# A change to a kernel

A Trainium2 kernel in raw Bass. Each change is traced through the code before it is run; then its result is given, and at the end why.

## The inputs

From the reference program:

~~~python
kernel_name = 'mk_cond_seq_d4_seqx_r2_28f49e'
~~~

The reference program's inputs, by name, type and shape:

~~~text
x: float32 [8, 512, 512]
cond_2048: float32 [8, 1024]
cond_1024: float32 [8, 512]
mask_BxS_ik0: int32 [8, 512]
mask_BxSx1_fk1: float32 [8, 512, 1]
mask_BxS_ff1: float32 [8, 512]
L0_cond_norm_scale: float32 [512]
L0_cond_norm_bias: float32 [512]
L0_cond_Wq: float32 [512, 512]
L0_cond_bq: float32 [512]
L0_cond_Wk: float32 [512, 512]
L0_cond_bk: float32 [512]
L0_cond_Wv: float32 [512, 512]
L0_cond_bv: float32 [512]
L0_cond_film_emb_W: float32 [1024, 1024]
L0_cond_film_emb_b: float32 [1024]
L0_cond_film_norm_scale: float32 [512]
L0_cond_film_norm_bias: float32 [512]
L0_cond_film_out_W: float32 [512, 512]
L0_cond_film_out_b: float32 [512]
L1_cond_ln_w: float32 [512]
L1_cond_ln_b: float32 [512]
L1_cond_Wq: float32 [512, 512]
L1_cond_bq: float32 [512]
L1_cond_Wk: float32 [512, 512]
L1_cond_bk: float32 [512]
L1_cond_Wv: float32 [512, 512]
L1_cond_bv: float32 [512]
L1_cond_W_emb: float32 [1024, 1024]
L1_cond_b_emb: float32 [1024]
L1_cond_ln2_w: float32 [512]
L1_cond_ln2_b: float32 [512]
L1_cond_W_out: float32 [512, 512]
L1_cond_b_out: float32 [512]
L2_cond_norm_w: float32 [512]
L2_cond_norm_b: float32 [512]
L2_cond_q_w: float32 [512, 512]
L2_cond_q_b: float32 [512]
L2_cond_k_w: float32 [512, 512]
L2_cond_k_b: float32 [512]
L2_cond_v_w: float32 [512, 512]
L2_cond_v_b: float32 [512]
L2_cond_emb_w: float32 [1024, 1024]
L2_cond_emb_b: float32 [1024]
L2_cond_sb_norm_w: float32 [512]
L2_cond_sb_norm_b: float32 [512]
L2_cond_out_w: float32 [512, 512]
L2_cond_out_b: float32 [512]
L3_cond_norm1_g: float32 [512]
L3_cond_norm1_b: float32 [512]
L3_cond_norm2_g: float32 [512]
L3_cond_norm2_b: float32 [512]
L3_cond_Wx: float32 [1024, 512]
L3_cond_bx: float32 [1024]
L3_cond_Wz: float32 [1024, 512]
L3_cond_bz: float32 [1024]
L3_cond_Wf: float32 [512, 1024]
L3_cond_bf: float32 [512]
L3_cond_Wada: float32 [1536, 1024]
L3_cond_bada: float32 [1536]
L3_cond_Wc1: float32 [1024, 1024]
L3_cond_bc1: float32 [1024]
L3_cond_Wc2: float32 [1024, 1024]
L3_cond_bc2: float32 [1024]
L3_cond_Wdbc1: float32 [96, 1024]
L3_cond_Wdt1: float32 [1024, 64]
L3_cond_bdt1: float32 [1024]
L3_cond_Alog1: float32 [1024, 16]
L3_cond_Dp1: float32 [1024]
L3_cond_Wdbc2: float32 [96, 1024]
L3_cond_Wdt2: float32 [1024, 64]
L3_cond_bdt2: float32 [1024]
L3_cond_Alog2: float32 [1024, 16]
L3_cond_Dp2: float32 [1024]
~~~

## The kernel

This version passes the check below. Parts that the changes do not touch are left out, as marked.

~~~python
import concourse.bass as bass
from concourse import mybir
from contextlib import ExitStack
F32 = mybir.dt.float32
I32 = mybir.dt.int32
ALU = mybir.AluOpType
ACT = mybir.ActivationFunctionType
AX = mybir.AxisListType
P = 128
B = 8
T = 512
D = 512
# ... lines 13 to 15 left out
TT = T // P
DT = D // P
ET = E // P
EPS = 1e-5
NEG = -1.0e30
SP_CAP = 40.0
NW, NB, BQ, BK, FS, FH, N2W, N2B = range(8)
# ... lines 23 to 26 left out
        for name, n, engine in plan:
            self.first[name] = len(self.by)
            self.by += [engine] * n
        for engine in set(self.by):
            self.per[engine] = self.by.count(engine)
        self.n = len(self.by)
    def full(self, b, name, k=0):
        return (b + 1) * self.n + self.first[name] + k + 1
    def drained(self, b, name, k=0):
        at = self.first[name] + k
        engine = self.by[at]
        return engine, (b + 1) * self.per[engine] + self.by[: at + 1].count(engine)
    def before(self, b, name, k, ring):
        at = self.first[name] + k - ring
# ... lines 41 to 43 left out
        engine = self.by[at + self.n]
        return engine, b * self.per[engine] + self.by[: at + self.n + 1].count(engine)
def absent(stages, eng, semaphore, by, b, first, n=1):
    plan = stages.plan
    at = [i[0] for i in plan].index(first)
    count = lambda part: sum(k for _, k, engine in part if by in ("pe", engine))
    if not count(plan[at:at + n]):
        return
    before = (b + 1) * count(plan) + count(plan[:at])
# ... lines 53 to 55 left out
class LayerSemaphores:
    def __init__(self, nc):
        self.nc, self.held = nc, []
    def take(self, name):
        self.held.append(self.nc.alloc_semaphore(name=name))
        return self.held[-1]
# ... lines 62 to 67 left out
        sb = lambda n, s, t=F32: ctx.enter_context(nc.sbuf_tensor("pro_" + n, s, t))
        sem = lambda n: sems.take("pro_" + n)
        cond = sb("cond", [B, E])
        ident = sb("ident", [P, P])
        silu_t = sb("silu_t", [P, ET, B])
        w_mod = [sb(f"w_mod{i}", [P, ET, 512]) for i in range(2)]
        cols = sb("cols", [P, 3, 8 * DT])
# ... lines 75 to 79 left out
        rows = [sb(f"rows{i}", [B, 512]) for i in range(2)]
# ... lines 81 to 90 left out
        full, drained, mod_step, ada_ready = sem("full"), sem("drained"), sem("mod_step"), sem("ada_ready")
# ... lines 92 to 131 left out
            def _(act):
                act.wait_ge(loaded, 96)
                act.activation(cond[:, :], cond[:, :], ACT.Silu).then_inc(silu_ready, 1)
                for i in range(2 * ET):
                    act.wait_ge(tile_full, i + 1)
                    if i >= 2:
                        act.wait_ge(stored[i % 2], 16 * (i // 2))
                    act.activation(wz_tile[i % 2][:, :], banks[6 + i % 2][:, :], ACT.Copy).then_inc(tile_ready, 1)
# ... lines 140 to 163 left out
                def turn(i):
                    pe.wait_ge(fused_ready, i + 1)
                    if i >= 2:
                        pe.wait_ge(tile_ready, i - 1)
                    for k in range(DT):
                        last = pe.transpose(banks[6 + i % 2][:, k * P:(k + 1) * P],
                                            wz_all[i // ET][:, i % ET, k * P:(k + 1) * P], ident[:, :])
                    last.then_inc(tile_full, 1)
# ... lines 172 to 275 left out
def attention_layer(nc, sems, d, mod_all, banks, layer, x_in, x_out):
    H = (16, 8, 16)[layer]
    dh = D // H
# ... lines 279 to 289 left out
        return banks[(4 if name in ("V", "YT", "K", "Q") else 0) + k]
    pre = f"l{layer}_"
    HG = 4
    NG = H // HG
    UNITS = TT * H
    with ExitStack() as ctx:
        sb = lambda n, s, t=F32: ctx.enter_context(nc.sbuf_tensor(pre + n, s, t))
        sem = lambda n: sems.take(pre + n)
        w = [sb(f"w{i}", [P, DT, D]) for i in range(4)]
        cols = sb("cols", [P, 8 * DT])
        rows = sb("rows", [P, 3, D])
        ident = sb("ident", [P, P])
        block_mask = sb("block_mask", [P, P])
        minus_half = sb("minus_half", [P, TT])
        keep_in = sb("keep_in", [P, B * TT], I32 if layer == 0 else F32)
        keep = sb("keep", [P, B * TT])
        mask_in = [sb(f"mask_in{j}", [P, T], I32 if layer == 0 else F32) for j in range(2)]
        mask_add = sb("mask_add", [P, T])
        x = [sb(f"x{j}", [P, TT, D]) for j in range(2)]
        out = [sb(f"out{j}", [P, TT, D]) for j in range(2)]
        xn = sb("xn", [P, TT, D])
        xn_t = sb("xn_t", [P, DT, T])
        k_t = sb("k_t", [P, DT, T])
        v_tm = sb("v_tm", [P, TT, D])
        q_t = sb("q_t", [P, DT, T])
        stats = sb("stats", [P, TT, 6])
        mv = sb("mv", [P, TT, 2])
        rstd = sb("rstd", [P, TT])
        y_stats = sb("y_stats", [P, TT, 6])
        y_mv = sb("y_mv", [P, TT, 2])
        y_rstd = sb("y_rstd", [P, TT])
# ... lines 321 to 323 left out
        q_sum = sb("q_sum", [P, TT, H])
        if linear:
            k_tm, q_tm, y = (sb(n, [P, TT, D]) for n in ("k_tm", "q_tm", "y"))
            h_t = sb("h_t", [P, DT, T])
            attn = sb("attn", [P, DT, P])
        else:
            prob = sb("prob", [P, 2 * HG, T])
            prob_t = sb("prob_t", [P, 2, HG, TT, T])
            y_t = sb("y_t", [P, DT, T])
            y, h_t = prob[:, 0:TT, :], prob[:, TT:2 * TT, :]
            s_max = sb("s_max", [P, TT * H])
        const_loaded, const_ready, passed = sem("const_loaded"), sem("const_ready"), sem("passed")
        half_ready = sem("half_ready")
        w_ready = [sem(f"w_ready{i}") for i in range(4)]
        x_loaded = [sem(f"x_loaded{j}") for j in range(2)]
        mask_loaded = [sem(f"mask_loaded{j}") for j in range(2)]
        x_stored = [sem(f"x_stored{j}") for j in range(2)]
        psum_full = sem("psum_full")
        drained = {"act": sem("act_drained"), "dve": sem("dve_drained")}
        mask_ready, stats_ready, mv_ready = sem("mask_ready"), sem("stats_ready"), sem("mv_ready")
        var_ready, rstd_ready, xn_ready, xb_ready = sem("var_ready"), sem("rstd_ready"), sem("xn_ready"), sem("xb_ready")
# ... lines 345 to 347 left out
        q_sum_ready, v_ready, out_ready = sem("q_sum_ready"), sem("v_ready"), sem("out_ready")
        y_stats_ready, y_mv_ready, y_var_ready = sem("y_stats_ready"), sem("y_mv_ready"), sem("y_var_ready")
        y_rstd_ready, yn_ready = sem("y_rstd_ready"), sem("yn_ready")
        s_full, s_drained, p_ready = sem("s_full"), sem("s_drained"), sem("p_ready")
        pt_full, pt_ready, pv_done, y_drained = sem("pt_full"), sem("pt_ready"), sem("pv_done"), sem("y_drained")
# ... lines 353 to 366 left out
        def wait_drained(b, name, k):
            engine, count = st.drained(b, name, k)
            return drained[engine], count
# ... lines 370 to 393 left out
            def scores(g):
                quad, t = g // TT, g % TT
                for i in range(HG):
                    if g > 0:
                        pe.wait_ge(s_drained, b * UNITS + g * HG + i - HG + 1)
                    head = slice(dh * i, dh * (i + 1))
                    pe.matmul(banks[i][:, :], q_t[head, quad, t * P:(t + 1) * P], k_t[head, quad, :],
                              start=True, stop=True).then_inc(s_full, 1)
# ... lines 402 to 409 left out
            def values(quad):
                pe.wait_ge(pt_ready, b * UNITS + (quad + 1) * TT * HG)
                if quad >= 2:
                    pe.wait_ge(y_drained, b * DT + quad - 1)
                for m in range(TT):
                    for i in range(HG):
                        h = quad * HG + i
                        last = pe.matmul(banks[6 + quad % 2][dh * i:dh * (i + 1), :], v_tm[:, m, h * dh:(h + 1) * dh],
                                         prob_t[:, quad % 2, i, m, :], start=(m == 0), stop=(m == TT - 1))
                last.then_inc(pv_done, 1)
# ... lines 420 to 433 left out
            def exps(g):
                for i in range(HG):
                    u = g * HG + i
                    act.wait_ge(s_drained, b * UNITS + u + 1)
                    h = (g // TT) * HG + i
                    act.activation(prob[:, u % (2 * HG), :], prob[:, u % (2 * HG), :], ACT.Exp, scale=-1.0,
                                   bias=s_max[:, u:u + 1],
                                   accum_out=q_sum[:, g % TT, h:h + 1]).then_inc(p_ready, 1)
# ... lines 442 to 444 left out
            def scores(g):
                for i in range(HG):
                    u = g * HG + i
                    dve.wait_ge(s_full, b * UNITS + u + 1)
                    if u >= 2 * HG:
                        dve.wait_ge(pt_full, b * UNITS + u - 2 * HG + 1)
                    dve.sem_inc(passed, 1)
                    dve.tensor_tensor_reduce(out=prob[:, u % (2 * HG), :], in0=banks[i][:, :],
                                             in1=mask_add[:, :], op0=ALU.add, op1=ALU.min, scale=-1.0,
                                             scalar=3.0e38, accum_out=s_max[:, u:u + 1]).then_inc(s_drained, 1)
            def y_copy(quad):
                dve.wait_ge(pv_done, b * NG + quad + 1)
                dve.tensor_copy(y_t[:, quad, :], banks[6 + quad % 2][:, :]).then_inc(y_drained, 1)
# ... lines 458 to 481 left out
        with nc.Block() as block:
# ... lines 483 to 492 left out
                def load(b, j):
                    sp.dma_start(x[j][:, :, :], x_in[b].rearrange("(t p) n -> p t n", p=P)).then_inc(x_loaded[j], 16)
                    sp.dma_start(mask_in[j][:, :], d[f"mask{layer}"][b].broadcast_to([P, T])).then_inc(mask_loaded[j], 16)
# ... lines 496 to 523 left out
                def norms(b, pair, j):
                    pool.wait_ge(mv_ready, (b + 1) * TT)
                    pool.sem_inc(passed, 1)
                    pool.tensor_scalar(rstd[:, :], mv[:, :, 1], EPS, 0.0, ALU.add, ALU.add).then_inc(var_ready, 1)
                    pool.wait_ge(var_ready, b + 1)
                    pool.tensor_tensor(rstd[:, :], rstd[:, :], minus_half[:, :], ALU.pow).then_inc(rstd_ready, 1)
                    pool.wait_ge(x_stored[j], pair * 16 + 16)
                    pool.sem_inc(passed, 1)
                    pool.wait_ge(xn_ready, (b + 1) * TT)
                    pool.tensor_tensor(out[j][:, :, :], x[j][:, :, :],
                                       rows[:, 2, :].unsqueeze(1).broadcast_to([P, TT, D]), ALU.add
                                       ).then_inc(xb_ready, 1)
# ... lines 536 to 549 left out
                def drain(b, name, k, out, func, **kw):
                    act.wait_ge(psum_full, st.full(b, name, k))
                    act.activation(out, bank_of(name, k)[:, :], func, **kw).then_inc(drained["act"], 1)
# ... lines 553 to 671 left out
            def _(dve):
# ... lines 673 to 679 left out
                col = lambda v, k: cols[:, v * DT + k:v * DT + k + 1]
                def norm_stats(b, src, out, agg, stats_sem, agg_sem):
                    for t in range(TT):
                        dve.bn_stats(out[:, t, :], src[:, t, :]).then_inc(stats_sem, 1)
                    for t in range(TT):
                        dve.wait_ge(stats_sem, b * TT + t + 1)
                        dve.sem_inc(passed, 1)
                        dve.bn_aggr(agg[:, t, :], out[:, t, :]).then_inc(agg_sem, 1)
                def mask(b, pair, j):
                    dve.wait_ge(mask_loaded[j], pair * 16 + 16)
                    if layer == 0:
                        dve.tensor_scalar(mask_add[:, :], mask_in[j][:, :], 1.0, NEG, ALU.is_equal, ALU.mult
                                          ).then_inc(mask_ready, 1)
                    else:
                        dve.tensor_scalar(mask_add[:, :], mask_in[j][:, :], 1.0, 1.0e6, ALU.subtract, ALU.mult
                                          ).then_inc(mask_ready, 1)
                def norms(b, pair, j):
                    if linear:
                        mask(b, pair, j)
                    dve.wait_ge(x_loaded[j], pair * 16 + 16)
                    norm_stats(b, x[j], stats, mv, stats_ready, mv_ready)
                    dve.wait_ge(rstd_ready, b + 1)
                    if not isinstance(b, int) or b > 0:
                        dve.wait_ge(psum_full, st.full(b - 2, "T", DT - 1))
                    for t in range(TT):
                        dve.tensor_scalar(xn[:, t, :], x[j][:, t, :], mv[:, t, 0:1], rstd[:, t:t + 1],
                                          ALU.subtract, ALU.mult).then_inc(xn_ready, 1)
# ... lines 707 to 710 left out
                        dve.scalar_tensor_tensor(k_t[:, k, :], bank_of("K", k)[:, :], col(BK, k), mask_add[:, :],
                                                 ALU.add, ALU.add).then_inc(drained["dve"], 1)
# ... lines 713 to 720 left out
                        dve.tensor_tensor(q_tm[:, t, :], bank_of("Q", t)[:, :], rows[:, 0, :], ALU.add
                                          ).then_inc(drained["dve"], 1)
# ... lines 723 to 728 left out
                def body(b, pair, j, last):
# ... lines 730 to 743 left out
                        dve.tensor_tensor(v_tm[:, t, :], bank_of("V", t)[:, :], rows[:, 1, :], ALU.add
                                          ).then_inc(drained["dve"], 1)
# ... lines 746 to 748 left out
                    if linear:
# ... lines 750 to 754 left out
                        dve.wait_ge(q_sum_ready, 2 * b + 1)
                        dve.reciprocal(q_sum[:, :, :], q_sum[:, :, :]).then_inc(q_sum_ready, 1)
                        for g in range(DT):
                            dve.wait_ge(psum_full, st.full(b, "A", g))
                            if layer == 0:
                                ins = dve.tensor_tensor(attn[:, g, :], bank_of("A", g)[:, 0:P], block_mask[:, :],
                                                        ALU.mult)
                            else:
                                ins = dve.scalar_tensor_tensor(attn[:, g, :], bank_of("A", g)[:, 0:P],
                                                               k_sum[:, g:g + 1], block_mask[:, :], ALU.mult, ALU.mult)
                            ins.then_inc(drained["dve"], 1)
                        dve.wait_ge(q_sum_ready, 2 * b + 2)
                        for t in range(TT):
                            dve.wait_ge(psum_full, st.full(b, "Y", t))
                            dve.tensor_tensor(y[:, t, :].rearrange("p (h e) -> p h e", e=dh),
                                              bank_of("Y", t)[:, :].rearrange("p (h e) -> p h e", e=dh),
                                              q_sum[:, t, :].unsqueeze(2).broadcast_to([P, H, dh]), ALU.mult
                                              ).then_inc(drained["dve"], 1)
                        dve.wait_ge(*wait_drained(b, "Y", TT - 1))
                    else:
                        dve.wait_ge(mask_ready, b + 2)
                        attention_dve(dve, b)
                    norm_stats(b, y, y_stats, y_mv, y_stats_ready, y_mv_ready)
                    dve.wait_ge(y_rstd_ready, b + 1)
                    for t in range(TT):
                        dve.tensor_scalar(y[:, t, :], y[:, t, :], y_mv[:, t, 0:1], y_rstd[:, t:t + 1],
                                          ALU.subtract, ALU.mult).then_inc(yn_ready, 1)
                    if last:
                        absent(st, dve, drained["dve"], "dve", b, "T", 2)
                        absent(st, dve, drained["dve"], "dve", b, "Q", 1)
                    elif linear:
                        next_k(b)
                        next_q(b)
                    dve.wait_ge(xb_ready, b + 1)
                    for t in range(TT):
                        dve.wait_ge(psum_full, st.full(b, "O", t))
                        dve.tensor_tensor(out[j][:, t, :], bank_of("O", t)[:, :], out[j][:, t, :], ALU.add
                                          ).then_inc(drained["dve"], 1)
                    dve.wait_ge(*wait_drained(b, "O", TT - 1))
                    dve.sem_inc(out_ready, TT)
                first = [i[0] for i in plan].index("T")
                absent(st, dve, drained["dve"], "dve", -1, plan[0][0], first)
                norms(0, 0, 0)
                if linear:
                    next_k(-1)
# ... lines 800 to 805 stand in the diff
        sem = lambda n: sems.take("fr_" + n)
        two = range(2)
        ident = sb("ident", [P, P])
        wx = sb("wx", [P, DT, E])
        w_dbc = sb("w_dbc", [P, 2, DT, 96])
        b_bias = sb("b_bias", [P, 2, 96])
        c_bias = sb("c_bias", [R + N, 2])
        bf_row = sb("bf_row", [P, D])
        minus_half = sb("minus_half", [P, TT])
        x = [sb(f"x{j}", [P, TT, D]) for j in two]
        ada = [sb(f"ada{j}", [P, 3, D]) for j in two]
        xs = [sb(f"xs{j}", [P, TT, D]) for j in two]
        xn = [sb(f"xn{j}", [P, TT, D]) for j in two]
        resid = sb("resid", [P, TT, D])
        xn_t = [sb(f"xn_t{j}", [P, DT, T]) for j in two]
        mx = sb("mx", [P, ET, T])
        dbc = [sb(f"dbc{s}", [R + N, T]) for s in two]
        b_tm = sb("b_tm", [P, TT, 2, N])
        stats = sb("stats", [P, TT, 6])
        mv = sb("mv", [P, TT, 2])
        rstd = sb("rstd", [P, TT])
# ... lines 827 to 829 left out
        cols = mod_all["ssm_cols"]
        const_loaded, half_ready = sem("const_loaded"), sem("half_ready")
        x_loaded, ada_loaded = [sem(f"x_loaded{j}") for j in two], [sem(f"ada_loaded{j}") for j in two]
        stats_ready, mv_ready, var_ready, rstd_ready = sem("stats"), sem("mv"), sem("var"), sem("rstd")
        stats2_ready, mv2_ready, var2_ready, rstd2_ready = sem("stats2"), sem("mv2"), sem("var2"), sem("rstd2")
        norm_ready, scale_ready, xs_ready, xn_ready = sem("norm"), sem("scale"), sem("xs"), sem("xn")
# ... lines 836 to 840 left out
        with nc.Block() as block:
            @block.sync
            def _(sp):
                sp.dma_start(ident[:, :], d["ident"]).then_inc(const_loaded, 16)
                sp.dma_start(b_bias[:, :, :].rearrange("p s n -> p (s n)"), d["dbc_bias_d"].broadcast_to([P, 192])
                             ).then_inc(const_loaded, 16)
                for s in range(2):
                    sp.dma_start(c_bias[:, s:s + 1], d["dbc_bias_d"][:, s * 96:s * 96 + R + N].rearrange("o n -> n o")
                                 ).then_inc(const_loaded, 16)
                sp.dma_start(bf_row[:, :], d["bf_row"].broadcast_to([P, D])).then_inc(const_loaded, 16)
                sp.dma_start(w_dbc[:, :, :, :].rearrange("p s k n -> p (s k n)"), d["wdbc_d"]).then_inc(const_loaded, 16)
                def load(b):
                    sp.dma_start(x[b % 2][:, :, :], x_in[b].rearrange("(t p) n -> p t n", p=P)
                                 ).then_inc(x_loaded[b % 2], 16)
                    sp.dma_start(ada[b % 2][:, :, :].rearrange("p r n -> p (r n)"),
                                 d["ada_d"][b:b + 1, :].broadcast_to([P, 3 * D])).then_inc(ada_loaded[b % 2], 16)
# ... lines 857 to 885 left out
            def _(pool):
# ... lines 887 to 894 left out
                def residual(b):
                    rows = lambda row: row.unsqueeze(1).broadcast_to([P, TT, D])
# ... lines 897 to 912 left out
            def _(act):
                act.wait_ge(const_loaded, 7 * 16)
                for b in range(B):
                    for k in range(DT):
                        act.wait_ge(t_full, b * DT + k + 1)
                        if k == 0 and b >= 2:
                            act.wait_ge(xn_stored, (b - 1) * 16)
                        act.activation(xn_t[b % 2][:, k, :], banks[k % 2], ACT.Identity, scale=cols[:, G2 + k:G2 + k + 1],
                                       bias=cols[:, B2 + k:B2 + k + 1]).then_inc(t_drained, 1)
                    for m in range(ET):
                        act.wait_ge(mx_full, b * ET + m + 1)
                        if m == 0 and b >= 1:
                            act.wait_ge(mx_stored, b * 32)
                        act.activation(mx[:, m, :], banks[6 + m % 2], ACT.Silu, bias=cols[:, BX + m:BX + m + 1]
                                       ).then_inc(mx_ready, 1)
            @block.tensor
            def _(pe):
# ... lines 930 to 965 left out
            def _(dve):
# ... lines 967 to 1018 left out
def scan_layer(nc, sems, d, mod_all, wide, x_out):
# ... lines 1020 to 1026 left out
    with ExitStack() as ctx:
        sb = lambda n, s: ctx.enter_context(nc.sbuf_tensor("sc_" + n, s, F32))
        sem = lambda n: sems.take("sc_" + n)
        two = range(2)
        ident = sb("ident", [P, P])
# ... lines 1032 to 1039 left out
        xn_t = sb("xn_t", [P, DT, T])
# ... lines 1041 to 1058 left out
        cols, bzc = mod_all["ssm_cols"], mod_all["bzc"]
# ... lines 1060 to 1062 left out
        const_loaded, const_ready, cap_ready = sem("const_loaded"), sem("const_ready"), sem("cap_ready")
# ... lines 1064 to 1071 left out
        z_full, z_direct, du_ready, turned, du_t_ready = sem("z_full"), sem("z_direct"), sem("du_ready"), sem("turned"), sem("du_t_ready")
# ... lines 1073 to 1075 left out
        o_full, o_drained, out_ready = sem("o_full"), sem("o_drained"), sem("out_ready")
        with nc.Block() as block:
# ... lines 1078 to 1296 left out
            def _(pe):
# ... lines 1298 to 1324 left out
                def turn(slot):
                    pe.wait_ge(du_ready, slot + 1)
                    for k in range(4):
                        last = pe.transpose(s_bank[:, k * P:(k + 1) * P], du[:, k::4], ident[:, :])
                    last.then_inc(turned, 1)
                def inputs(chunk):
# ... lines 1331 to 1338 left out
                    for k in range(4):
                        for i in range(2):
                            rows = slice(i * 64, (i + 1) * 64)
# ... lines 1342 to 1348 left out
                def sums(quad, h):
# ... lines 1350 to 1354 left out
                    for i in range(2):
                        n = 2 * h + i
                        for g in range(2):
                            to = (g + i) % 2
                            ins = pe.matmul(acc[g][to * 64:(to + 1) * 64, :], half[g * 64:(g + 1) * 64, :],
# ... lines 1360 to 1411 left out
            def _(dve):
# ... lines 1413 to 1449 left out
                def scans(chunk):
                    slot, quad = chunk // 8, chunk // 2
                    s = slot // 8 % 2
                    order = slice(None, None, -1 if s else 1)
# ... lines 1454 to 1457 left out
                    for i in range(2):
                        step = chunk * 2 + i
                        dve.wait_ge(decay_ready, step + 1)
                        dve.tensor_tensor_scan(state[quad % STATES][:, step % 4, order], decay[step % DECAYS][:, order],
                                               pair[:, i, order], 0.0, ALU.mult, ALU.add).then_inc(scanned, 1)
# ... lines 1463 to 1480 left out
def program(nc, d, out):
    with ExitStack() as ctx:
        wide = [ctx.enter_context(nc.psum_tensor(f"wide{i}", [P, 1024], F32)) for i in range(4)]
        banks = [wide[i // 2][:, (i % 2) * 512:(i % 2 + 1) * 512] for i in range(8)]
        sb = lambda n, s: ctx.enter_context(nc.sbuf_tensor(n, s, F32))
        mod_all = {"gain": sb("gain", [P, 3, DT, B]), "shift": sb("shift", [P, 3, DT, B]),
                   "ssm_cols": sb("ssm_cols", [P, 72]), "bzc": sb("bzc", [P, 16])}
        d = dict(d)
        for name, shape in (("wz_tiles", [2 * ET, P, D]), ("wdbc_d", [P, 2 * DT * 96]), ("dbc_bias_d", [1, 192]),
                            ("ada_d", [B, 3 * D]), ("x1", [B, T, D]), ("x2", [B, T, D]), ("x3", [B, T, D]),
                            ("resid_d", [B, T, D]), ("xn_d", [B, P, DT * T]), ("mx_d", [B, ET, P, T]),
                            ("dlt_d", [B, 2, R, T]), ("c_d", [B, 2, N, T]), ("b_d", [B, T, 2 * N])):
            d[name] = nc.dram_tensor(name, shape, F32, kind="Internal").ap()
        cols_loaded = ctx.enter_context(nc.semaphore("cols_loaded"))
        with nc.Block() as block:
            @block.sync
            def _(sp):
                sp.dma_start(mod_all["ssm_cols"][:, :], d["ssm_cols"]).then_inc(cols_loaded, 16)
                sp.wait_ge(cols_loaded, 16)
        sems = LayerSemaphores(nc)
        prologue(nc, sems, d, mod_all, banks)
        sems.clear()
        attention_layer(nc, sems, d, mod_all, banks, 0, d["x"], d["x1"])
# ... lines 1504 to 1510 stand in the diff
        scan_layer(nc, sems, d, mod_all, wide, out)
def kernel(**inputs):
    import numpy as np
    import concourse.bacc as bacc
    from concourse.bass_utils import run_bass_kernel_spmd
    v = {k: np.asarray(a) for k, a in inputs.items()}
    col = lambda a: a.reshape(-1, P).T
    layers = [
        dict(n="L0_cond_", nw="norm_scale", nb="norm_bias", wq="Wq", wk="Wk", wv="Wv", wo="film_out_W", bq="bq",
             bk="bk", bv="bv", bo="film_out_b", mw="film_emb_W", mb="film_emb_b", n2w="film_norm_scale",
             n2b="film_norm_bias"),
        dict(n="L1_cond_", nw="ln_w", nb="ln_b", wq="Wq", wk="Wk", wv="Wv", wo="W_out", bq="bq", bk="bk", bv="bv",
             bo="b_out", mw="W_emb", mb="b_emb", n2w="ln2_w", n2b="ln2_b"),
        dict(n="L2_cond_", nw="norm_w", nb="norm_b", wq="q_w", wk="k_w", wv="v_w", wo="out_w", bq="q_b", bk="k_b",
             bv="v_b", bo="out_b", mw="emb_w", mb="emb_b", n2w="sb_norm_w", n2b="sb_norm_b"),
# ... lines 1526 to 1528 left out
    arrays = {
        "x": v["x"],
        "cond": v["cond_2048"],
        "ident": np.eye(P, dtype=np.float32),
        "block_masks": np.stack([np.kron(np.eye(P // w), np.ones((w, w))) for w in (32, 64)], 1).astype(np.float32),
        "att_w": np.stack([np.stack([g(l, k) for k in ("wq", "wk", "wv", "wo")]) for l in layers]),
        "mod_w": np.stack([g(l, "mw") for l in layers]),
        "att_cols": np.stack([np.concatenate([col(a) for a in (g(l, "nw"), g(l, "nb"), g(l, "bq"), g(l, "bk"),
                                                               g(l, "mb")[:D], g(l, "mb")[D:], g(l, "n2w"),
# ... lines 1538 to 1568 left out
~~~

## The check

Each version is built for the chip and then run in the instruction-level simulator with its race detector on. The run must end, and the outputs must be finite and agree with the reference within bounds. A version can fail by a data race, a semaphore race, a deadlock, NaN or inf, wrong values, a read of memory that it has not written, or a refusal by the build. The simulator fills memory that was never written with NaN and refuses most reads of bytes that still belong to an earlier tile.

## Change 1, to the kernel above

~~~diff
--- before.py
+++ after.py
@@ -800,6 +800,423 @@
                     next_q(-1)
                 absent(st, dve, drained["dve"], "dve", -1, "O", 1)
                 batches(dve, body)
+def softmax_layer(nc, sems, d, mod_all, banks, x_in, x_out):
+    layer, H = 2, 16
+    dh = D // H
+    HG = 4
+    GROUPS = (H // HG) * TT
+    STEPS = B * GROUPS
+    PT_RING = 2
+    ENGINE = {"YT": "dve", "T": "act", "K": "act", "TY": "act", "Q": "act", "O": "dve", "V": "dve"}
+    s_banks, t_banks, v_bank, f_bank = banks[0:4], banks[4:6], banks[6], banks[7]
+    order = [(name, 0, k) for name in ("T", "K", "Q", "V") for k in range(4)]
+    start, slots = len(order), {}
+    for b in range(B):
+        around = [("YT", b - 1), ("T", b + 1), ("K", b + 1), ("TY", b - 1), ("Q", b + 1), ("O", b - 1), ("V", b + 1)]
+        mine = [(name, c, k) for name, c in around for k in range(4)]
+        for i, part in enumerate(mine):
+            if 0 <= part[1] < B:
+                at = 2 + i * 2 * (GROUPS - 1) // len(mine)
+                slots.setdefault((b * GROUPS + at // 2, at % 2), []).append(part)
+                order.append(part)
+    order += [(name, B - 1, k) for name in ("YT", "TY", "O") for k in range(4)]
+    place = {part: i for i, part in enumerate(order)}
+    def full(name, b, k):
+        return place[name, b, k] + 1
+    def drained_count(at):
+        engine = ENGINE[order[at][0]]
+        return engine, sum(ENGINE[p[0]] == engine for p in order[:at + 1])
+    with ExitStack() as ctx:
+        sb = lambda n, s: ctx.enter_context(nc.sbuf_tensor("l2_" + n, s, F32))
+        sem = lambda n: sems.take("l2_" + n)
+        two = range(2)
+        w = [sb(f"w{i}", [P, DT, D]) for i in range(4)]
+        cols = sb("cols", [P, 8 * DT])
+        rows = sb("rows", [P, 2, D])
+        ident = sb("ident", [P, P])
+        minus_half = sb("minus_half", [P, TT])
+        keep = sb("keep", [P, B * TT])
+        mask_in = sb("mask_in", [P, T])
+        mask_add = [sb(f"mask_add{j}", [P, T]) for j in two]
+        x = sb("x", [P, TT, D])
+        out = [sb(f"out{j}", [P, TT, D]) for j in two]
+        xn = sb("xn", [P, TT, D])
+        xn_t = sb("xn_t", [P, DT, T])
+        k_t = [sb(f"k_t{j}", [P, DT, T]) for j in two]
+        q_t = [sb(f"q_t{j}", [P, DT, T]) for j in two]
+        v_tm = [sb(f"v_tm{j}", [P, TT, D]) for j in two]
+        prob = sb("prob", [P, 2 * HG, T])
+        prob_t = sb("prob_t", [P, PT_RING, HG, TT * P])
+        y_t = sb("y_t", [P, DT, T])
+        y = sb("y", [P, TT, D])
+        h_t = sb("h_t", [P, DT, T])
+        s_max = sb("s_max", [P, 2 * HG])
+        q_sum = [sb(f"q_sum{j}", [P, TT, H]) for j in two]
+        stats = sb("stats", [P, TT, 6])
+        mv = sb("mv", [P, TT, 2])
+        rstd = sb("rstd", [P, TT])
+        y_stats = sb("y_stats", [P, TT, 6])
+        y_mv = sb("y_mv", [P, TT, 2])
+        y_rstd = sb("y_rstd", [P, TT])
+        const_loaded, half_ready = sem("const_loaded"), sem("half_ready")
+        w_ready = [sem(f"w_ready{i}") for i in range(4)]
+        x_loaded, mask_loaded = sem("x_loaded"), sem("mask_loaded")
+        x_stored = [sem(f"x_stored{j}") for j in two]
+        f_full, drained = sem("f_full"), {"act": sem("f_act"), "dve": sem("f_dve")}
+        s_full, s_drained, p_ready, pt_full = sem("s_full"), sem("s_drained"), sem("p_ready"), sem("pt_full")
+        pt_ready = [sem("pt_dve"), sem("pt_act")]
+        pv_done, y_drained = sem("pv_done"), sem("y_drained")
+        mask_ready, stats_ready, mv_ready, var_ready = sem("mask_ready"), sem("stats"), sem("mv"), sem("var")
+        rstd_ready, xn_ready, xb_ready, v_ready = sem("rstd"), sem("xn"), sem("xb"), sem("v_ready")
+        y_stats_ready, y_mv_ready, y_var_ready = sem("y_stats"), sem("y_mv"), sem("y_var")
+        y_rstd_ready, yn_ready, q_sum_ready, out_ready = sem("y_rstd"), sem("yn"), sem("q_sum"), sem("out_ready")
+        def wait_drained(eng, name, b, k):
+            engine, count = drained_count(place[name, b, k])
+            eng.wait_ge(drained[engine], count)
+        with nc.Block() as block:
+            @block.sync
+            def _(sp):
+                sp.dma_start(cols[:, :], d["att_cols"][:, layer, :]).then_inc(const_loaded, 16)
+                sp.dma_start(rows[:, :, :].rearrange("p r n -> p (r n)"),
+                             d["att_rows"][layer:layer + 1, D:3 * D].broadcast_to([P, 2 * D])).then_inc(const_loaded, 16)
+                sp.dma_start(ident[:, :], d["ident"]).then_inc(const_loaded, 16)
+                sp.dma_start(keep[:, :], d["mask2_t"]).then_inc(const_loaded, 16)
+                def load(b):
+                    sp.dma_start(x[:, :, :], x_in[b].rearrange("(t p) n -> p t n", p=P)).then_inc(x_loaded, 16)
+                def load_mask(b):
+                    sp.dma_start(mask_in[:, :], d["mask2"][b].broadcast_to([P, T])).then_inc(mask_loaded, 16)
+                load(0)
+                load_mask(0)
+                for i in (1, 0, 2):
+                    sp.dma_start(w[i][:, :, :], d["att_w"][layer, i].rearrange("(k p) n -> p k n", p=P)
+                                 ).then_inc(w_ready[i], 16)
+                sp.wait_ge(xb_ready, 1)
+                load(1)
+                sp.dma_start(w[3][:, :, :], d["att_w"][layer, 3].rearrange("(k p) n -> p k n", p=P)
+                             ).then_inc(w_ready[3], 16)
+                for b in range(B):
+                    if b + 1 < B:
+                        sp.wait_ge(mask_ready, b + 1)
+                        load_mask(b + 1)
+                    if b >= 1:
+                        sp.wait_ge(out_ready, b * TT)
+                        sp.dma_start(x_out[b - 1].rearrange("(t p) n -> p t n", p=P), out[(b - 1) % 2][:, :, :]
+                                     ).then_inc(x_stored[(b - 1) % 2], 16)
+                    if b + 2 < B:
+                        sp.wait_ge(xb_ready, b + 2)
+                        load(b + 2)
+                sp.wait_ge(out_ready, B * TT)
+                sp.dma_start(x_out[B - 1].rearrange("(t p) n -> p t n", p=P), out[(B - 1) % 2][:, :, :]
+                             ).then_inc(x_stored[(B - 1) % 2], 16)
+                for j in range(2):
+                    sp.wait_ge(x_stored[j], B // 2 * 16)
+            @block.gpsimd
+            def _(pool):
+                pool.memset(minus_half[:, :], -0.5).then_inc(half_ready, 1)
+                pool.wait_ge(half_ready, 1)
+                pool.wait_ge(const_loaded, 4 * 16)
+                def norms(b):
+                    pool.wait_ge(mv_ready, (b + 1) * TT)
+                    pool.tensor_scalar(rstd[:, :], mv[:, :, 1], EPS, 0.0, ALU.add, ALU.add).then_inc(var_ready, 1)
+                    pool.wait_ge(var_ready, b + 1)
+                    pool.tensor_tensor(rstd[:, :], rstd[:, :], minus_half[:, :], ALU.pow).then_inc(rstd_ready, 1)
+                    if b >= 2:
+                        pool.wait_ge(x_stored[b % 2], b // 2 * 16)
+                    pool.wait_ge(xn_ready, (b + 1) * TT)
+                    pool.tensor_tensor(out[b % 2][:, :, :], x[:, :, :],
+                                       rows[:, 1, :].unsqueeze(1).broadcast_to([P, TT, D]), ALU.add
+                                       ).then_inc(xb_ready, 1)
+                def y_norms(b):
+                    pool.wait_ge(y_mv_ready, (b + 1) * TT)
+                    pool.tensor_scalar(y_rstd[:, :], y_mv[:, :, 1], EPS, 0.0, ALU.add, ALU.add).then_inc(y_var_ready, 1)
+                    pool.wait_ge(y_var_ready, b + 1)
+                    pool.tensor_tensor(y_rstd[:, :], y_rstd[:, :], minus_half[:, :], ALU.pow).then_inc(y_rstd_ready, 1)
+                norms(0)
+                for b in range(1, B):
+                    if b >= 2:
+                        y_norms(b - 2)
+                    norms(b)
+                y_norms(B - 2)
+                y_norms(B - 1)
+            @block.scalar
+            def _(act):
+                act.wait_ge(const_loaded, 4 * 16)
+                col = lambda v, k: cols[:, v * DT + k:v * DT + k + 1]
+                def drain(name, b, k):
+                    if ENGINE[name] != "act":
+                        return
+                    act.wait_ge(f_full, full(name, b, k))
+                    if name == "T":
+                        ins = act.activation(xn_t[:, k, :], f_bank, ACT.Identity, scale=col(NW, k), bias=col(NB, k))
+                    elif name == "K":
+                        ins = act.activation(k_t[b % 2][:, k, :], f_bank, ACT.Identity, bias=col(BK, k))
+                    elif name == "Q":
+                        ins = act.activation(q_t[b % 2][:, k, :], f_bank, ACT.Identity, bias=col(BQ, k))
+                    else:
+                        ins = act.activation(h_t[:, k, :], f_bank, ACT.Silu, scale=mod_all["gain"][:, layer, k, b:b + 1],
+                                             bias=mod_all["shift"][:, layer, k, b:b + 1])
+                    ins.then_inc(drained["act"], 1)
+                def exps(step, i):
+                    u = step * HG + i
+                    b, g = step // GROUPS, step % GROUPS
+                    h = (g // TT) * HG + i
+                    act.wait_ge(s_drained, u + 1)
+                    act.activation(prob[:, u % (2 * HG), :], prob[:, u % (2 * HG), :], ACT.Exp, scale=-1.0,
+                                   bias=s_max[:, u % (2 * HG):u % (2 * HG) + 1],
+                                   accum_out=q_sum[b % 2][:, g % TT, h:h + 1]).then_inc(p_ready, 1)
+                def turned(step, i):
+                    u = step * HG + i
+                    act.wait_ge(pt_full, u + 1)
+                    if step >= PT_RING:
+                        act.wait_ge(pv_done, step - PT_RING + 1)
+                    act.activation(prob_t[:, step % PT_RING, i, :], t_banks[u % 2], ACT.Copy).then_inc(pt_ready[1], 1)
+                for part in order[:start]:
+                    drain(*part)
+                for i in range(HG):
+                    exps(0, i)
+                for step in range(STEPS):
+                    more = step + 1 < STEPS
+                    if more:
+                        exps(step + 1, 0)
+                        exps(step + 1, 1)
+                    for part in slots.get((step, 0), []):
+                        drain(*part)
+                    turned(step, 2)
+                    if more:
+                        exps(step + 1, 2)
+                    turned(step, 3)
+                    if more:
+                        exps(step + 1, 3)
+                    for part in slots.get((step, 1), []):
+                        drain(*part)
+                for k in range(4):
+                    drain("TY", B - 1, k)
+            @block.tensor
+            def _(pe):
+                pe.wait_ge(const_loaded, 4 * 16)
+                wq, wk, wv, wo = w
+                def filler(name, b, k):
+                    at = place[name, b, k]
+                    if at >= 1:
+                        engine, count = drained_count(at - 1)
+                        pe.wait_ge(drained[engine], count)
+                    if name == "YT":
+                        if k == 0:
+                            pe.wait_ge(y_drained, (b + 1) * DT)
+                        for i in range(4):
+                            last = pe.transpose(f_bank[:, i * P:(i + 1) * P], y_t[:, i, k * P:(k + 1) * P], ident[:, :])
+                    elif name == "T":
+                        if k == 0:
+                            pe.wait_ge(xn_ready, (b + 1) * TT)
+                        for i in range(4):
+                            last = pe.transpose(f_bank[:, i * P:(i + 1) * P], xn[:, i, k * P:(k + 1) * P], ident[:, :])
+                    elif name == "TY":
+                        if k == 0:
+                            pe.wait_ge(yn_ready, (b + 1) * TT)
+                        for i in range(4):
+                            last = pe.transpose(f_bank[:, i * P:(i + 1) * P], y[:, i, k * P:(k + 1) * P], ident[:, :])
+                    elif name in ("K", "Q"):
+                        weight = wk if name == "K" else wq
+                        if b == 0:
+                            pe.wait_ge(w_ready[1 if name == "K" else 0], 16)
+                        for i in range(DT):
+                            last = pe.matmul(f_bank, weight[:, i, k * P:(k + 1) * P], xn_t[:, i, :],
+                                             start=(i == 0), stop=(i == DT - 1))
+                    else:
+                        src, weight = (xn_t, wv) if name == "V" else (h_t, wo)
+                        if b == 0:
+                            pe.wait_ge(w_ready[2 if name == "V" else 3], 16)
+                        for i in range(DT):
+                            last = pe.matmul(f_bank, src[:, i, k * P:(k + 1) * P], weight[:, i, :],
+                                             start=(i == 0), stop=(i == DT - 1))
+                    last.then_inc(f_full, 1)
+                def scores(step):
+                    b, g = step // GROUPS, step % GROUPS
+                    quad, t = g // TT, g % TT
+                    if g == 0:
+                        wait_drained(pe, "K", b, DT - 1)
+                        wait_drained(pe, "Q", b, DT - 1)
+                    for i in range(HG):
+                        if step > 0:
+                            pe.wait_ge(s_drained, (step - 1) * HG + i + 1)
+                        head = slice(dh * i, dh * (i + 1))
+                        pe.matmul(s_banks[i], q_t[b % 2][head, quad, t * P:(t + 1) * P], k_t[b % 2][head, quad, :],
+                                  start=True, stop=True).then_inc(s_full, 1)
+                def turn(step, i):
+                    u = step * HG + i
+                    pe.wait_ge(p_ready, u + 1)
+                    if i >= 2:
+                        pe.wait_ge(pt_ready[0], step * 2 + i - 1)
+                    elif step >= 1:
+                        pe.wait_ge(pt_ready[1], step * 2 - 1 + i)
+                    for m in range(TT):
+                        last = pe.transpose(t_banks[u % 2][:, m * P:(m + 1) * P],
+                                            prob[:, u % (2 * HG), m * P:(m + 1) * P], ident[:, :])
+                    last.then_inc(pt_full, 1)
+                def values(step):
+                    b, g = step // GROUPS, step % GROUPS
+                    quad, t = g // TT, g % TT
+                    if g == 0:
+                        pe.wait_ge(v_ready, (b + 1) * TT)
+                    for j in range(2):
+                        pe.wait_ge(pt_ready[j], 2 * (step + 1))
+                    if t == 0 and step >= TT:
+                        pe.wait_ge(y_drained, step // TT)
+                    for m in range(TT):
+                        for i in range(HG):
+                            h = quad * HG + i
+                            last = pe.matmul(v_bank[dh * i:dh * (i + 1), t * P:(t + 1) * P],
+                                             v_tm[b % 2][:, m, h * dh:(h + 1) * dh],
+                                             prob_t[:, step % PT_RING, i, m * P:(m + 1) * P],
+                                             start=(m == 0), stop=(m == TT - 1))
+                    last.then_inc(pv_done, 1)
+                for part in order[:start]:
+                    filler(*part)
+                scores(0)
+                for step in range(STEPS):
+                    if step + 1 < STEPS:
+                        scores(step + 1)
+                    turn(step, 0)
+                    turn(step, 1)
+                    for part in slots.get((step, 0), []):
+                        filler(*part)
+                    turn(step, 2)
+                    turn(step, 3)
+                    if step >= 1:
+                        values(step - 1)
+                    for part in slots.get((step, 1), []):
+                        filler(*part)
+                values(STEPS - 1)
+                for name in ("YT", "TY", "O"):
+                    for k in range(4):
+                        if name == "O" and k == 0:
+                            wait_drained(pe, "TY", B - 1, DT - 1)
+                        filler(name, B - 1, k)
+            @block.vector
+            def _(dve):
+                dve.wait_ge(const_loaded, 4 * 16)
+                def mask(b):
+                    dve.wait_ge(mask_loaded, (b + 1) * 16)
+                    dve.tensor_scalar(mask_add[b % 2][:, :], mask_in[:, :], 1.0, 1.0e6, ALU.subtract, ALU.mult
+                                      ).then_inc(mask_ready, 1)
+                def norm_stats(b):
+                    dve.wait_ge(x_loaded, (b + 1) * 16)
+                    for t in range(TT):
+                        dve.bn_stats(stats[:, t, :], x[:, t, :]).then_inc(stats_ready, 1)
+                    for t in range(TT):
+                        dve.wait_ge(stats_ready, b * TT + t + 1)
+                        dve.bn_aggr(mv[:, t, :], stats[:, t, :]).then_inc(mv_ready, 1)
+                def normed(b):
+                    dve.wait_ge(rstd_ready, b + 1)
+                    if b >= 1:
+                        dve.wait_ge(f_full, full("T", b - 1, DT - 1))
+                    for t in range(TT):
+                        dve.tensor_scalar(xn[:, t, :], x[:, t, :], mv[:, t, 0:1], rstd[:, t:t + 1],
+                                          ALU.subtract, ALU.mult).then_inc(xn_ready, 1)
+                def y_norm_stats(b):
+                    wait_drained(dve, "YT", b, TT - 1)
+                    for t in range(TT):
+                        dve.bn_stats(y_stats[:, t, :], y[:, t, :]).then_inc(y_stats_ready, 1)
+                    for t in range(TT):
+                        dve.wait_ge(y_stats_ready, b * TT + t + 1)
+                        dve.bn_aggr(y_mv[:, t, :], y_stats[:, t, :]).then_inc(y_mv_ready, 1)
+                def y_normed(b):
+                    dve.wait_ge(y_rstd_ready, b + 1)
+                    for t in range(TT):
+                        dve.tensor_scalar(y[:, t, :], y[:, t, :], y_mv[:, t, 0:1], y_rstd[:, t:t + 1],
+                                          ALU.subtract, ALU.mult).then_inc(yn_ready, 1)
+                def inverse_sums(b):
+                    dve.wait_ge(p_ready, (b + 1) * GROUPS * HG)
+                    dve.reciprocal(q_sum[b % 2][:, :, :], q_sum[b % 2][:, :, :]).then_inc(q_sum_ready, 1)
+                def drain(name, b, k):
+                    if ENGINE[name] != "dve":
+                        return
+                    dve.wait_ge(f_full, full(name, b, k))
+                    if name == "YT":
+                        dve.wait_ge(q_sum_ready, b + 1)
+                        dve.tensor_tensor(y[:, k, :].rearrange("p (h e) -> p h e", e=dh),
+                                          f_bank.rearrange("p (h e) -> p h e", e=dh),
+                                          q_sum[b % 2][:, k, :].unsqueeze(2).broadcast_to([P, H, dh]), ALU.mult
+                                          ).then_inc(drained["dve"], 1)
+                    elif name == "V":
+                        dve.tensor_tensor(v_tm[b % 2][:, k, :], f_bank, rows[:, 0, :], ALU.add
+                                          ).then_inc(drained["dve"], 1)
+                        wait_drained(dve, "V", b, k)
+                        dve.tensor_scalar(v_tm[b % 2][:, k, :], v_tm[b % 2][:, k, :],
+                                          keep[:, b * TT + k:b * TT + k + 1], None, ALU.mult).then_inc(v_ready, 1)
+                    else:
+                        dve.wait_ge(xb_ready, b + 1)
+                        dve.tensor_tensor(out[b % 2][:, k, :], f_bank, out[b % 2][:, k, :], ALU.add
+                                          ).then_inc(drained["dve"], 1)
+                        wait_drained(dve, "O", b, k)
+                        dve.sem_inc(out_ready, 1)
+                def maxima(step, i):
+                    u = step * HG + i
+                    b = step // GROUPS
+                    dve.wait_ge(s_full, u + 1)
+                    if step >= 2:
+                        dve.wait_ge(pt_full, u - 2 * HG + 1)
+                    if step % GROUPS == 0 and i == 0:
+                        dve.wait_ge(mask_ready, b + 1)
+                    dve.tensor_tensor_reduce(out=prob[:, u % (2 * HG), :], in0=s_banks[i], in1=mask_add[b % 2][:, :],
+                                             op0=ALU.add, op1=ALU.min, scale=-1.0, scalar=3.0e38,
+                                             accum_out=s_max[:, u % (2 * HG):u % (2 * HG) + 1]).then_inc(s_drained, 1)
+                def turned(step, i):
+                    u = step * HG + i
+                    dve.wait_ge(pt_full, u + 1)
+                    if step >= PT_RING:
+                        dve.wait_ge(pv_done, step - PT_RING + 1)
+                    dve.tensor_copy(prob_t[:, step % PT_RING, i, :], t_banks[u % 2]).then_inc(pt_ready[0], 1)
+                def y_copy(quad):
+                    dve.wait_ge(pv_done, (quad + 1) * TT)
+                    if quad >= TT:
+                        dve.wait_ge(f_full, full("YT", quad // TT - 1, TT - 1))
+                    dve.tensor_copy(y_t[:, quad % DT, :], v_bank).then_inc(y_drained, 1)
+                mask(0)
+                norm_stats(0)
+                normed(0)
+                for part in order[:start]:
+                    drain(*part)
+                for i in range(HG):
+                    maxima(0, i)
+                for step in range(STEPS):
+                    b, g = step // GROUPS, step % GROUPS
+                    more = step + 1 < STEPS
+                    if g == 0 and b >= 1:
+                        inverse_sums(b - 1)
+                    if more:
+                        maxima(step + 1, 0)
+                        maxima(step + 1, 1)
+                    turned(step, 0)
+                    if more:
+                        maxima(step + 1, 2)
+                    turned(step, 1)
+                    if more:
+                        maxima(step + 1, 3)
+                    for part in slots.get((step, 0), []):
+                        drain(*part)
+                    if g == 0 and b + 1 < B:
+                        norm_stats(b + 1)
+                    if g == 1 and b + 1 < B:
+                        normed(b + 1)
+                    if g == 3 and b >= 1:
+                        y_norm_stats(b - 1)
+                    if g == 5 and b >= 1:
+                        y_normed(b - 1)
+                    if g == 8 and b + 1 < B:
+                        mask(b + 1)
+                    if g % TT == 0 and step >= TT:
+                        y_copy(step // TT - 1)
+                    for part in slots.get((step, 1), []):
+                        drain(*part)
+                y_copy(B * DT - 1)
+                inverse_sums(B - 1)
+                for k in range(4):
+                    drain("YT", B - 1, k)
+                y_norm_stats(B - 1)
+                y_normed(B - 1)
+                for k in range(4):
+                    drain("O", B - 1, k)
 def front_layer(nc, sems, d, mod_all, banks, x_in):
     with ExitStack() as ctx:
         sb = lambda n, s: ctx.enter_context(nc.sbuf_tensor("fr_" + n, s, F32))
@@ -1504,7 +1921,7 @@
         sems.clear()
         attention_layer(nc, sems, d, mod_all, banks, 1, d["x1"], d["x2"])
         sems.clear()
-        attention_layer(nc, sems, d, mod_all, banks, 2, d["x2"], d["x3"])
+        softmax_layer(nc, sems, d, mod_all, banks, d["x2"], d["x3"])
         sems.clear()
         front_layer(nc, sems, d, mod_all, banks, d["x3"])
         sems.clear()
~~~

### Trace

1. The diff, hunk by hunk.
- Hunk 1 adds `softmax_layer`. It has its own SBUF buffers, `s_banks` (banks 0-3), `t_banks` (4-5), `v_bank` 6, `f_bank` 7, a static filler order, and queues for SP, Pool, ACT, PE and DVE.
- Hunk 2 replaces the layer 2 call of `attention_layer` by `softmax_layer`, reading `x2` and writing `x3`.

2. Space, in bytes per partition.
- `w` 32768; `cols` 128, `rows` 4096, `ident` 512, `minus_half` 16, `keep` 128; masks 6144.
- `x` 8192, `out` 16384, `xn` and `xn_t` 16384; `k_t`, `q_t`, `v_tm` 49152; `prob` and `prob_t` 32768; `y_t`, `y`, `h_t` 24576; small buffers 832.
- These total 192080, and `mod_all` adds 1120. The Trainium skill (SBUF) gives about 208 KiB usable, 212992. It fits by about 19 KiB.

3. Schedule of fillers. GROUPS = 16, STEPS = 128, and a full window has 28 parts at `2 + i * 30 // 28`.
- YT(b-1) takes at 2..5, so g = 1, 1, 2, 2. T(b+1) takes at 6..9, so g = 3, 3, 4, 4. K(b+1) takes g = 5, 5, 6, 6.
- TY(b-1) takes at 14, 15, 17, 18, so g = 7, 7, 8, 9. Q(b+1) runs from g = 9 to g = 11, O(b-1) from g = 11 to g = 13, V(b+1) from g = 13 to g = 15.
- The last `at` is 30, g = 15 half 0. Every part fits its window.

4. The single filler bank. Could a filler overwrite `f_bank` before its drain? `filler` waits for `drained_count(at - 1)` on the engine that drains the previous part. K(0,0) thus waits for the drain of T(0,3), which also completes `xn_t`. T(1,0) follows V(0,3) on PE, so `xn_t` is no longer read when ACT rewrites it after `f_full`. The bank chain closes.

5. Score and transpose rings.
- `scores(step)` waits `s_drained >= (step-1)*4+i+1`, the drain of the same bank.
- `turn(1,0)` waits `pt_ready[1] >= 1`, ACT's copy of (0,2) out of `t_banks[0]`. `turn(1,2)` waits `pt_ready[0] >= 3`, DVE's copy of (1,0). Both are the previous user of the bank.
- `maxima(2,0)`, u = 8, waits `pt_full >= 1`. That transpose came after exp 0, so `prob` slot 0 and `s_max` slot 0 are both free.
- DVE and ACT count on separate semaphores, so no wait is met by the other's increment.

6. Is `prob_t`, with two slots, rewritten early? `turned(2,*)` waits `pv_done >= 1`, and `values(0)` runs at PE step 1 after its turns. At PE step 2 the DVE copies can therefore proceed. At the middle trip, step 16, the wait is `pv_done >= 15`, and `values(14)` is issued at PE step 15. No cycle arises there.

7. `v_bank` and `y_t`. `values(4)` waits `y_drained >= 1`; DVE's `y_copy(0)` at step 4 waits `pv_done >= 4`. `values(3)` is issued at PE step 4 after turns whose DVE copies precede `y_copy(0)`. In its own 32-partition quadrant each start matmul writes a new column range with earlier ranges finished, so clearing has_written bits over the bank on that quadrant harms nothing: the Trainium skill (PSUM) says only bits are cleared, and only on the quadrants the matmul writes, so the other heads' open groups keep theirs.

8. Window 0 norm traffic.
- DVE does `norm_stats(0)`, `normed(0)`. Pool's `norms(0)` raises `rstd_ready` to 1, and after `xn_ready >= 4` raises `xb_ready` to 1. SP then loads `x` for batch 1.
- At step 0 DVE runs `norm_stats(1)`, giving `mv_ready` = 8. Pool's loop at b = 1 skips `y_norms` and runs `norms(1)`, giving `rstd_ready` = 2.
- At step 1 `normed(1)` waits `rstd_ready >= 2` and the last T(0) transpose, both available. PE's T(1,0) at step 3 finds `xn_ready` = 8. `xb_ready` reaches 2 and SP loads batch 2.

9. Window 1, steps 16 to 31, on DVE.
- Step 16: `inverse_sums(0)` waits `p_ready >= 64`, met by exps of step 15. `norm_stats(2)` raises `mv_ready` to 12. `y_copy(3)` follows.
- Step 17: YT(0,0) is drained, then `if g == 1 and b + 1 < B: normed(b + 1)` calls `normed(2)`, whose first line is `dve.wait_ge(rstd_ready, b + 1)`, that is `rstd_ready >= 3`.
- Only `norms` increments `rstd_ready`. Its third call is `norms(2)`.

10. Does Pool reach `norms(2)`? Its loop reads `if b >= 2: y_norms(b - 2)` and then `norms(b)`. At b = 2 it first enters `y_norms(0)`, whose first line is `pool.wait_ge(y_mv_ready, (b + 1) * TT)`, that is `y_mv_ready >= 4`.
- `y_mv_ready` is incremented only in `y_norm_stats`. Its first call is under `if g == 3 and b >= 1`, at step 19.
- DVE's queue holds step 19 behind the step 17 wait. DVE therefore needs Pool's `norms(2)`, and Pool needs DVE's `y_norm_stats(0)`. The cycle closes.

11. Could another increment break it? `rstd_ready` stands at 2 and `y_mv_ready` at 0; ACT, PE and SP raise neither. The names `y_mv` and `mv` are separate semaphores. Timing cannot change the order within either queue. The loop offset was also checked: `norms(2)` in the Pool loop is b = 2, and `normed(2)` on DVE belongs to window b = 1. The two y-norm orders differ by these two steps.

12. Remaining places, before the stall. V's second DVE operation waits for the first through `wait_drained`, and YT's drain waits `q_sum_ready`. `mask(1)` writes the other `mask_add` slot after `mask_loaded >= 32`. Pool instructions touch SBUF only. The supplier of `mask2_t` is left out and carries no part of the verdict.

13. Weighing. No space fault or race shows up in the traced stretch before step 17. The crossed wait between DVE's `normed(2)` and Pool's `y_norms(0)` is met on every schedule. The forecast is a run that stops in the second batch window of the new layer, with PE, ACT and SP then starving behind DVE.

Verdict before the run: it deadlocks (chance of passing: 3 in 100).

### Result

The version deadlocked.

~~~text
DeadlockException: Deadlock detected!
simulate(): machine quiescent with 21 timeline(s) still parked — deadlock:
  core 0 I-16083: parked on SemWait { wait: SyncWait { sync_type: semaphore, id: 126, ant_name: Some("l2_rstd"), wait_mode: sem_ge_imm, wait_value: Some(3), wait_reg: None }, receive_overhead_ns: 11 }
  core 0 I-5867: parked on SemWait { wait: SyncWait { sync_type: semaphore, id: 136, ant_name: Some("l2_out_ready"), wait_mode: sem_ge_imm, wait_value: Some(4), wait_reg: None }, receive_overhead_ns: 0 }
  core 0 I-5922: parked on SemWait { wait: SyncWait { sync_type: semaphore, id: 131, ant_name: Some("l2_y_mv"), wait_mode: sem_ge_imm, wait_value: Some(4), wait_reg: None }, receive_overhead_ns: 35 }
  core 0 I-6303: parked on SemWait { wait: SyncWait { sync_type: semaphore, id: 115, ant_name: Some("l2_s_drained"), wait_mode: sem_ge_imm, wait_value: Some(77), wait_reg: None }, receive_overhead_ns: 8 }
[cut]
~~~

## Trying a fix

Steps 9 and 10 found it: "l2_rstd" at 3 is `normed(2)`, "l2_y_mv" at 4 is Pool's `y_norms(0)`. The repair must run `y_norms(b - 2)` after `rstd_ready` but before the `x_stored` wait of `norms(b)`, which itself needs those norms; swapping the two calls would deadlock again.

~~~diff
--- before.py
+++ after.py
@@ -922,4 +922,5 @@
                     pool.tensor_tensor(rstd[:, :], rstd[:, :], minus_half[:, :], ALU.pow).then_inc(rstd_ready, 1)
                     if b >= 2:
+                        y_norms(b - 2)
                         pool.wait_ge(x_stored[b % 2], b // 2 * 16)
                     pool.wait_ge(xn_ready, (b + 1) * TT)
@@ -934,6 +935,4 @@
                 norms(0)
                 for b in range(1, B):
-                    if b >= 2:
-                        y_norms(b - 2)
                     norms(b)
                 y_norms(B - 2)
~~~

Pool now follows DVE: `rstd_ready` reaches 3 for step 17, `y_norms(0)` serves step 19, and `x_stored[0] >= 16` comes after O(0) at steps 27 to 29. `xb_ready` 3 then releases the load of batch 3 for step 32. The last two `y_norms` calls still give eight in all. No count or buffer changes. Batches beyond step 17 have never run, so a hidden race or wrong value is the remaining risk. Chance of passing: 85 in 100.

The patched version passed the check.

The run confirms that the crossed waits are gone and that all eight batches finish with values in bounds; the patched version was not run on a chip. The patch cures the fault: Pool takes the two norms in the order in which the Vector queue serves them. It keeps the new layer whole. The bias add of batch `b` follows `y_norms(b - 2)` on Pool as it did before; only the two `rstd` instructions of `norms(b)` now run ahead of `y_norms(b - 2)`. The word "must" in the try was too strong: by the printed code, DVE could instead run `normed(b + 1)` after `y_norm_stats(b - 1)` at `g == 3`, which would match Pool's old order (not run).

## Why change 1 failed

Each queue runs in program order, so two queues that exchange handshakes have to take them in compatible orders. The Trainium skill (PSUM) calls the VectorE and GpSimdE queues strict FIFO, so a chip would hang as well (not run). Before the change, layer 2 used the queues of `attention_layer`. Their batch order is partly left out, so it is only likely that this order kept the two norms matched.

The trace in hindsight. The forecast was right, by the real cause. Steps 9 and 10 decided it, and they hold. The first result settles that the version built and got as far as step 17. Step 12 set the left-out `mask2_t` supplier aside, and the verdict did not rest on it. The patched version showed no second fault, in the simulator only. Step 11 compared the two norm orders but did not look at the `x_stored` wait inside `norms`, which rules out a plain swap of the calls as a repair.

To carry over. When work for several batches is interleaved statically over engines, list the order of the handshakes on each queue, for a batch where all of them are active and for the first and last batches too, and look for a cycle, which may run through more than two queues. When a helper is moved, check each wait inside it separately, since one helper may hold waits that belong on both sides of another.
